# A change to a kernel

A Trainium2 kernel in raw Bass. Each change is traced through the code before it is run; then its result is given, and at the end why.

## The inputs

From the reference program:

~~~python
kernel_name = 'mk_conv_preact_d1_conv_nhwc768_r2_8650c2'
_drawn_inputs = setup_inputs
def setup_inputs(seed: int=0):
    np.random.seed(seed)
    _w = jnp.asarray
    def _rec_inputs():
        import jax
        import jax.numpy as jnp
        _gk = jax.random.key(seed)
        x = -0.0002221 + 1 * jax.random.normal(jax.random.fold_in(_gk, 1), (8, 32, 32, 384), jnp.float32)
        return x
    x = _rec_inputs()
    def _L0_conv_setup():
        import jax, jax.numpy as jnp
        import numpy as np
        DIM = 384
        NUM_BLOCKS = 4
        BLOCK = DIM // NUM_BLOCKS
        SCALE = 0.02
        def _block_mul(t, w):
            return jnp.einsum('...bd,bdk->...bk', t, w)
        key = jax.random.key(seed)
        ks = jax.random.split(key, 7)
        x = jax.random.normal(ks[0], (8, 32, 32, DIM), dtype=jnp.float32)
        w1 = SCALE * jax.random.normal(ks[1], (2, NUM_BLOCKS, BLOCK, BLOCK), dtype=jnp.float32)
        b1 = SCALE * jax.random.normal(ks[2], (2, NUM_BLOCKS, BLOCK), dtype=jnp.float32)
        w2 = SCALE * jax.random.normal(ks[3], (2, NUM_BLOCKS, BLOCK, BLOCK), dtype=jnp.float32)
        b2 = SCALE * jax.random.normal(ks[4], (2, NUM_BLOCKS, BLOCK), dtype=jnp.float32)
        lim = 1.0 / np.sqrt(DIM)
        bias_w = jax.random.uniform(ks[5], (DIM, DIM), minval=-lim, maxval=lim, dtype=jnp.float32)
        bias_b = jax.random.uniform(ks[6], (DIM,), minval=-lim, maxval=lim, dtype=jnp.float32)
        return {'x': x, 'w1': w1, 'b1': b1, 'w2': w2, 'b2': b2, 'bias_w': bias_w, 'bias_b': bias_b}
    _L0_conv_all = _L0_conv_setup()
    _L0_conv_in = {k: v for k, v in _L0_conv_all.items() if k in ('w1', 'b1', 'w2', 'b2', 'bias_w', 'bias_b')}
    del _L0_conv_all
    return {'x': x, 'L0_conv_w1': _L0_conv_in['w1'], 'L0_conv_b1': _L0_conv_in['b1'], 'L0_conv_w2': _L0_conv_in['w2'], 'L0_conv_b2': _L0_conv_in['b2'], 'L0_conv_bias_w': _L0_conv_in['bias_w'], 'L0_conv_bias_b': _L0_conv_in['bias_b']}
def setup_inputs(seed=0):
    import zlib
    import numpy as np
    out = dict(_drawn_inputs(seed))
    spreads = {}
    factors = {'L0_conv_b1': 8.0}
    for name, (base, spread) in spreads.items():
        noise = np.random.default_rng([zlib.crc32(name.encode()), seed]).standard_normal(out[name].shape)
        drawn = base * np.exp(spread * noise) if base else spread * noise
        out[name] = jnp.asarray(drawn.astype(out[name].dtype))
    for name, factor in factors.items():
        out[name] = (out[name] * factor).astype(out[name].dtype)
    return out
~~~

## The kernel

This version passes the check below. Parts that the changes do not touch are left out, as marked.

~~~python
import numpy as np
import concourse.bass as bass
from concourse import mybir
from contextlib import ExitStack
BATCHES, SIDE, CH = 8, 32, 384
# ... lines 6 to 12 stand in the diff
def fourier_tables():
    w = np.arange(SIDE)
    width = np.zeros((2, 4, SIDE, 2, 2, 2, 16))
    for kind in range(2):
        for j in range(2):
            first = kind == 0 and j == 0
            for kw in range(17):
                c = np.cos(2 * np.pi * kw * w / SIDE) / ROOT
                s = -np.sin(2 * np.pi * kw * w / SIDE) / ROOT
                t = width[kind, 2 * j:2 * j + 2]
                half = np.sqrt(0.5)
                if kw in (0, 16):
                    x = kw // 16
                    if first:
# ... lines 27 to 51 left out
    rows = height.reshape(SIDE, TILES, 2, 2)
# ... lines 53 to 74 left out
    back = width.copy()
    back[..., 0:15] *= 2
    width = width.reshape(2, 128, 2, 64)
    back = back.reshape(2, 128, 2, 64)
    inv = np.zeros((3, 128, 128))
    for n, (kind, odd) in enumerate(((0, 0), (1, 0), (1, 1))):
        r, i = back[kind, :, 0].T, back[kind, :, 1].T
        inv[n] = np.concatenate([i, r] if odd else [r, i])
    const = np.zeros((2, TILES, 2, 2))
    for t in range(TILES):
        got = width[0 if t == 0 else 1].sum(0).reshape(2, 2, 2, 16)[..., 15]
        const[:, t] = np.where(np.abs(got) < 1e-9, 0, got)
# ... lines 87 to 102 stand in the diff
Z_EVAC = 2.0 ** -7
H_EVAC = 1 / H_SCALE
# ... lines 105 to 111 stand in the diff
    TAB16[_name] = (TAB16W, TAB16W + _wide)
    TAB16W += _wide
def constants():
    width, hgt, xf, xi, inv, const = fourier_tables()
    own, block3 = group_tables()
    tab = np.zeros((128, TABW))
    tab16 = np.zeros((128, TAB16W))
# ... lines 119 to 121 left out
    put("width", width.reshape(2, 128, 128).transpose(1, 0, 2))
# ... lines 123 to 125 left out
    put("heightT", H_SCALE * np.concatenate([hgt[0].T, hgt[1].T], axis=1))
# ... lines 127 to 147 left out
    return tab, np.stack([high, low], axis=1), marks.astype(np.float16)
def spectral_block_kernel(nc, x, w1, b1, b1h, w2, w2t, b2, bias_wt, bias_b, tab_d, tab16_d, marks_d, out):
# ... lines 150 to 154 left out
    AX = mybir.AxisListType
    ctx = ExitStack()
    with ctx:
        def sb(name, shape, dt=f32):
            return ctx.enter_context(nc.sbuf_tensor(name, shape, dt))
        def sem(name):
# ... lines 161 to 167 stand in the diff
        r = sb("r", [128, 2, 9, CH], f16)
        rho = sb("rho", [128, 2, BLOCKS, 2, 2, 512], f16)
        rhoX = sb("rhoX", [128, 2, BLOCKS, 2, 32], f16)
        g = sb("g", [128, TILES, CH])
        tab = sb("tab", [128, TABW])
        tab16 = sb("tab16", [128, 2, TAB16W], f16)
        w1R = sb("w1R", [128, 2, BLOCKS, 2, BC], f16)
        w1I = sb("w1I", [128, 2, BLOCKS, 2, BC], f16)
# ... lines 176 to 193 stand in the diff
        peaks1 = sb("peaks1", [128, 2])
        peaks2 = sb("peaks2", [128, 3])
        power = sb("power", [128, 2])
# ... lines 197 to 202 left out
        def view(buf, at, rows, *dims):
            n = int(np.prod(dims))
            names = "abcd"[:len(dims)]
            flat = buf[0:rows, :, :].rearrange("k t c -> k (t c)")[:, at:at + n]
            return flat.rearrange(f"k ({' '.join(names)}) -> k {' '.join(names)}", **dict(zip(names, dims)))
        w1raw = view(o_sb, 0, 128, BLOCKS, 2, BC)
        biasraw = view(o_sb, 768, 128, 3, CH)
        w2raw = view(o_sb, 1920, 128, BLOCKS, 2, BC)
        w2f = view(g, 0, 128, BLOCKS, 4, BC)
        w2T = view(g, 1536, BC, BLOCKS, 2, BC + 3)
        banks = [ctx.enter_context(nc.psum_tensor(f"bank{i}", [128, 512], f32)) for i in range(8)]
# ... lines 214 to 219 stand in the diff
        tables_in = sem("tables_in")
        w1_in = sem("w1_in")
# ... lines 222 to 227 left out
        w1r_ready = sem("w1r_ready")
# ... lines 229 to 240 left out
        y_prod = sem("y_prod")
        y_raw = sem("y_raw")
        y_sq = sem("y_sq")
        mean_prod = sem("mean_prod")
        var_prod = sem("var_prod")
        dve_step = sem("dve_step")
        std_ready = sem("std_ready")
# ... lines 248 to 253 stand in the diff
        spec_prod = sem("spec_prod")
        spec_sum = sem("spec_sum")
# ... lines 256 to 258 left out
        rhoh_ready = sem("rhoh_ready")
        rhol_ready = sem("rhol_ready")
        rhoB_ready = sem("rhoB_ready")
        g_prod = sem("g_prod")
        gr_ready = sem("gr_ready")
        gi_ready = sem("gi_ready")
# ... lines 265 to 271 stand in the diff
            return tab16[0:rows, :, TAB16[name][0]:TAB16[name][1]]
        width = T("width").rearrange("k (a m) -> k a m", a=2)
        height = T("height").rearrange("k s (a m) -> k s a m", a=2)
        heightT = T("heightT").rearrange("k s (a m) -> k s a m", a=2)
# ... lines 276 to 282 stand in the diff
        def w1_loads():
            for q in range(3):
# ... lines 285 to 288 left out
        def b1_loads():
            yield b1s[:, 0:2, :], b1h.rearrange("(o h) n -> o h n", o=1).to_broadcast([128, 2, CH])
            for ri in range(2):
                yield b1s[64 * ri:64 * ri + 64, 2, :], b1[ri].rearrange("(o b) n -> o (b n)", o=1).to_broadcast([64, CH])
# ... lines 293 to 306 left out
        def mark_loads():
            for blk in range(BLOCKS):
# ... lines 309 to 315 stand in the diff
            return rho[0:BC, s, 2 * half:2 * half + 2, :, :, :].rearrange("k b a x m -> k (b a) x m")[:, :, 0, t:512:4]
        def rho_blocks(s, half):
            return rho[0:BC, s, 2 * half:2 * half + 2, :, :, :].rearrange("k b a x (c p) -> k (b a) x c p", p=16)
        def rho_x(s, j, bank):
            bs = slice(2 * (j - 8), 2 * (j - 8) + 2)
            src = bank[0:BC, 0:264].rearrange("k (c m) -> k c m", m=66)
            ab = rho[0:BC, s, bs, :, :, :].rearrange("k b a x m -> k (b a x m)")[:, 15:4096:16].rearrange("k (c m) -> k c m", m=64)
            return ab, rhoX[0:BC, s, bs, :, 15:32:16].rearrange("k b a m -> k (b a) m"), src[:, :, 0:64], src[:, :, 64:66]
# ... lines 324 to 329 left out
        def _(sp):
            def load(b, p):
                for h in range(2):
                    sp.dma_start(x_sb[p][:, 4 * h:4 * h + 4, :].rearrange("p t c -> p (t c)"),
                                 x[b, :, h * 4 * CH:(h + 1) * 4 * CH]).then_inc(x_loaded[p][h], 16)
            sp.dma_start(tab[:, 0:WIDTH_COLS], tab_d[:, 0:WIDTH_COLS]).then_inc(width_in, 16)
            load(0, 0)
            sp.dma_start(b1small[:, :], b1.rearrange("a b n -> (a b) n")).then_inc(w1_in, 16)
            sp.wait_ge(w1_zeroed, 1)
            for dst, src in w1_loads():
                sp.dma_start(dst, src).then_inc(w1_in, 16)
            sp.dma_start(tab[:, WIDTH_COLS:TABW], tab_d[:, WIDTH_COLS:TABW]).then_inc(consts_in, 16)
            sp.wait_ge(zeroed, N_ZERO)
            with nc.allow_non_contiguous_dma(reason="one column of 96 per block"):
                for dst, src in w2_loads():
                    sp.dma_start(dst, src).then_inc(w2_in, 16)
            for dst, src in bias_loads():
                sp.dma_start(dst, src).then_inc(bias_in, 16)
            sp.dma_start(tab16[:, :, :], tab16_d).then_inc(tables_in, 16)
            for dst, src in b1_loads():
                sp.dma_start(dst, src).then_inc(b1_in, 16)
            load(1, 1)
            for dst, src in mark_loads():
                sp.dma_start(dst, src).then_inc(marks_in, 16)
            def store(b):
                for h in range(2):
# ... lines 356 to 365 stand in the diff
                sp.wait_ge(stored[h], 16 * BATCHES + 16)
        @block.tensor
        def _(pe):
            def mm(o, lhsT, rhs, start, stop, **kw):
# ... lines 370 to 412 stand in the diff
                        pe.wait_ge(zh_ready, 9 * b + u - 2)
                        pe.wait_ge(zl_ready, 9 * b + u - 2)
                    bank = b_bank[u % 3]
                    if u < 8:
                        t, half = u // 2, u % 2
                        for k in range(2):
                            blk = 2 * half + k
                            K = 128 if blk < 3 else BC
                            o = bank[:, 192 * k:192 * k + 192]
                            for part, w in ((0, w1R), (1, w1I)):
                                S = [y[p][0:K, s, blk, part, t:512:4] for s in range(2)]
                                W = [w[0:K, s, blk, :, :].rearrange("k a n -> k (a n)") for s in range(2)]
                                last = mm3(o, S, W, part == 0, part == 1)
                    else:
                        for part in range(2):
                            for blk in range(BLOCKS):
                                K = 128 if blk < 3 else BC
                                S = [y[p][0:K, s, blk, :, :].rearrange("k a n -> k (a n)")[:, 15:1024:16] for s in range(2)]
                                W = [w1R[0:K, s, blk, part, :] for s in range(2)]
                                last = mm3(bank[64 * part:64 * part + 64, 96 * blk:96 * blk + 96], S, W, True, True)
                    last.then_inc(z_prod, 1)
            def p3(b, u, first):
                if first and u == 0:
                    pe.wait_ge(tables_in, 16)
                    pe.wait_ge(w2_forms, 2)
                if u == 0:
                    pe.wait_ge(gr_ready, 8 * b + 8)
                elif u == 1:
                    pe.wait_ge(gi_ready, 8 * b + 8)
                elif u == 2:
                    pe.wait_ge(gi_ready, 8 * b + 6)
                else:
                    pe.wait_ge(spec_sum, 9 * b + u - 2)
                pe.wait_ge(zh_ready, 9 * b + u + 1)
                pe.wait_ge(zl_ready, 9 * b + u + 1)
                rows = 96 if u in (6, 7) else 128
# ... lines 449 to 466 stand in the diff
                            last = mm3(bank[0:BC, 128 * c:128 * c + 128], [r[0:K, s, j, BC * c:BC * c + BC] for s in range(2)],
                                       [heightT[0:K, s, j // 6, :] for s in range(2)], True, True)
                    else:
                        for c in range(2):
                            blk = 2 * (j - 8) + c
                            last = mm3(bank[0:BC, 132 * c:132 * c + 132], [r[:, s, 8, BC * blk:BC * blk + BC] for s in range(2)],
                                       [xi[:, s, :] for s in range(2)], True, True)
                    last.then_inc(rho_prod, 1)
            def c2_bias(b, p, gi, first):
                if first and gi == 0:
# ... lines 477 to 480 left out
                elif gi % 2:
                    pe.wait_ge(gr_ready, 8 * b + 8 + (gi - 3) + 2)
# ... lines 483 to 487 left out
            def c2_rho(b, gi, first):
# ... lines 489 to 492 left out
                bank = c_bank[gi % 3]
                for blk in range(BLOCKS):
                    parts = [(bank[:, BC * blk:BC * blk + BC], rho[:, :, blk, ri, part, 128 * q:128 * q + 128], ri, 2 * part + ri) for ri in range(2)]
                    if gi == 1:
                        parts += [(bank[0:32, BC * blk:BC * blk + BC], rhoX[:, :, blk, ri, :], ri, ri) for ri in range(2)]
                    for o, S, ri, w in parts:
                        K = BC + 3 if ri == 0 else BC
                        mm(o, S[0:K, 0], w2s[0:K, 0, blk, w, :], False, False, skip_group_check=True)
                        mm(o, S[0:K, 0], w2s[0:K, 1, blk, w, :], False, False, skip_group_check=True)
                        last = mm(o, S[0:BC, 1], w2s[0:BC, 0, blk, w, :], False, blk == BLOCKS - 1 and o is parts[-1][0], skip_group_check=True)
                last.then_inc(g_prod, 1)
            def p6(b):
                for t in range(TILES):
                    if t >= 3:
                        pe.wait_ge(o_ready, 8 * b + 8 + t - 2)
                    pe.wait_ge(gr_ready, 8 * b + 8 + 2 * (t // 2) + 2)
                    pe.wait_ge(gi_ready, 8 * b + 8 + 2 * (t // 2) + 2)
                    mm(b_bank[t % 3][:, 0:CH], inv[:, 0 if t == 0 else 1 + t % 2, :], g[:, t, :], True, True).then_inc(o_prod, 1)
            def image(b, p, more=True, first=False):
# ... lines 512 to 523 stand in the diff
                pe.wait_ge(rhol_ready, 10 * b + 10)
                for gi in range(8):
                    if gi >= 3:
                        c2_bias(b, p, gi, first)
                    if gi == 1:
                        pe.wait_ge(rhoB_ready, 4 * b + 4)
                    c2_rho(b, gi, first)
                    if gi == 1 and more:
                        mean(b + 1)
                    if gi == 3 and more:
# ... lines 534 to 540 stand in the diff
                for blk in range(BLOCKS):
                    M = BC + 3 if k == 0 else BC
                    last = mm(c_bank[k][0:M, 96 * blk:96 * blk + 96], w2T[:, blk, k, 0:M], w2raw[0:BC, blk, 1, :], True, True)
                last.then_inc(w2_prod, 1)
# ... lines 545 to 547 left out
            image(0, 0, first=True)
            with pe.Fori(1, BATCHES - 2, 2) as b:
                for p in range(2):
                    image(b + p, 1 - p)
            image(BATCHES - 1, 1, more=False)
        @block.gpsimd
        def _(pool):
# ... lines 555 to 559 left out
            def all_peak(own, over_all):
                nc.gpsimd.partition_all_reduce(over_all, own, 128, bass.bass_isa.ReduceOp.max).then_inc(peak_reduced, 1)
            pool.wait_ge(peak_ready, 1)
            all_peak(extreme[:, 0:2], peaks1[:, :])
# ... lines 564 to 567 left out
            do(nc.gpsimd.tensor_scalar(w2f[0:BC, :, 1, :], w2raw[0:BC, :, 1, :], -1.0, None, ALU.mult))
            do(nc.gpsimd.tensor_scalar(w2f[BC:BC + 3, :, 0, :], w2raw[BC:BC + 3, :, 0, :], rowscale[BC:BC + 3, :], None, ALU.mult))
            pool.wait_ge(second_largest, 2)
            do(nc.gpsimd.tensor_copy(extreme[BC:BC + 3, 4:5], extreme[BC:BC + 3, 2:3]))
            do(nc.gpsimd.memset(extreme[BC:BC + 3, 2:3], 0.0))
            pool.wait_ge(s1_ready, 1)
            do(nc.gpsimd.tensor_tensor(extreme[:, 2:5], extreme[:, 2:5], coef[:, 2:5], ALU.mult))
            do(nc.gpsimd.tensor_scalar(extreme[:, 3:5], extreme[:, 3:5], s1[:, :], None, ALU.mult))
            all_peak(extreme[:, 2:5], peaks2[:, :])
        @block.scalar
# ... lines 578 to 599 stand in the diff
                bank = c_bank[(2 * q) % 3]
                nc.scalar.activation(g[0:64, 2 * q, :], bank[0:64, 0:CH], ACT.Copy, scale=unscale[0:64, :]).then_inc(gr_ready, 1)
                nc.scalar.activation(g[64:128, 2 * q + 1, :], bank[64:128, 0:CH], ACT.Copy, scale=unscale[64:128, :]).then_inc(gr_ready, 1)
            def r_high(b, u):
                rows = 96 if u in (6, 7) else 128
                act.wait_ge(spec_sum, 9 * b + u + 1)
                nc.scalar.activation(r[0:rows, 0, u, :], rsum[0:rows, u, :], ACT.Relu).then_inc(rh_ready, 1)
            def weight_high(dst, src, scale, ready):
                nc.scalar.activation(dst[0], src, ACT.Copy, scale=scale).then_inc(ready, 1)
            def copy_b(b):
                act.wait_ge(rhoh_ready, 10 * b + 8)
                for half in range(2):
                    v = rho_blocks(0, half)
                    nc.scalar.activation(v[:, :, 1, :, 0:15], v[:, :, 0, :, 0:15], ACT.Copy).then_inc(rhoB_ready, 1)
            def image(b, p, more=True, first=False):
                for u in range(9):
                    act.wait_ge(z_prod, 9 * b + u + 1)
# ... lines 617 to 623 stand in the diff
                        act.wait_ge(s2_ready, 1)
                        weight_high(*bias_parts, bias_ready)
                    if first and m == 4:
# ... lines 627 to 633 stand in the diff
                    if j < 8:
                        nc.scalar.activation(rho_ab(0, j), bank[0:BC, :].rearrange("k (c m) -> k c m", m=128), ACT.Copy, scale=H_EVAC).then_inc(rhoh_ready, 1)
                    else:
                        xab, xc, src_ab, src_c = rho_x(0, j, bank)
                        nc.scalar.activation(xc, src_c, ACT.Copy, scale=H_EVAC)
                        nc.scalar.activation(xab, src_ab, ACT.Copy, scale=H_EVAC).then_inc(rhoh_ready, 1)
                copy_b(b)
                if more:
                    square(b + 1, 0)
                    square(b + 1, 1)
# ... lines 644 to 650 stand in the diff
                    y_high(b + 1, 1 - p, 0)
                    y_high(b + 1, 1 - p, 1)
# ... lines 653 to 674 stand in the diff
                for p in range(2):
                    image(b + p, 1 - p)
            image(BATCHES - 1, 1, more=False)
        @block.vector
        def _(dve):
            def stat(b, k):
                dve.wait_ge(dve_step, NSTEP * b + k)
            def step(ins):
# ... lines 683 to 739 stand in the diff
            def spectrum_sum(b, u):
                rows = 96 if u in (6, 7) else 128
                dve.wait_ge(spec_prod, 9 * b + u + 1)
                nc.vector.scalar_tensor_tensor(out=rsum[0:rows, u, :], in0=c_bank[u % 3][0:rows, 0:CH], scalar=H_EVAC,
                                               in1=b1s[0:rows, 2 if u == 8 else u % 2, :], op0=ALU.mult, op1=ALU.add).then_inc(spec_sum, 1)
            def r_low(b, u):
                rows = 96 if u in (6, 7) else 128
                dve.wait_ge(spec_sum, 9 * b + u + 1)
                dve.wait_ge(rh_ready, 9 * b + u + 1)
                nc.vector.scalar_tensor_tensor(out=r[0:rows, 1, u, :], in0=rsum[0:rows, u, :], scalar=0.0, in1=r[0:rows, 0, u, :],
                                               op0=ALU.max, op1=ALU.subtract).then_inc(rl_ready, 1)
            def g_imag(b, q):
                dve.wait_ge(g_prod, 8 * b + 2 * q + 2)
                bank = c_bank[(2 * q + 1) % 3]
                nc.vector.tensor_scalar(g[64:128, 2 * q, :], bank[0:64, 0:CH], unscale[0:64, :], None, ALU.mult).then_inc(gi_ready, 1)
                nc.vector.tensor_scalar(g[0:64, 2 * q + 1, :], bank[64:128, 0:CH], unscale[64:128, :], None, ALU.mult).then_inc(gi_ready, 1)
            def image(b, p, more=True, first=False):
                for u in range(9):
# ... lines 758 to 781 stand in the diff
                        if j == 8:
                            dve.wait_ge(rhol_ready, 10 * b + 8)
                        xab, xc, src_ab, src_c = rho_x(1, j, bank)
                        hab, hc, _, _ = rho_x(0, j, bank)
                        low(xc, src_c, H_EVAC, hc)
                        low(xab, src_ab, H_EVAC, hab).then_inc(rhol_ready, 1)
# ... lines 788 to 790 left out
                if more:
                    channel_means(b + 1)
                g_imag(b, 0)
                if more:
                    moments(b + 1)
                g_imag(b, 1)
                if more:
                    scales(b + 1)
                    y_low(b + 1, 1 - p, 0)
                    y_low(b + 1, 1 - p, 1)
# ... lines 801 to 807 stand in the diff
                    if t % 4 == 0:
                        dve.wait_ge(stored[t // 4], 16 * b + 16)
                    bank = b_bank[t % 3]
                    nc.vector.tensor_tensor(o_sb[:, t, 0:288].rearrange("p (i q) -> p i q", q=3), bank[:, 0:288].rearrange("p (i q) -> p i q", q=3),
                                            x_sb[p][:, t, :].rearrange("p (i q) -> p i q", q=4)[:, :, 0:3], ALU.add)
                    nc.vector.tensor_tensor(o_sb[:, t, 288:384].rearrange("p (i c) -> p i c", c=3), bank[:, 288:384].rearrange("p (i c) -> p i c", c=3),
# ... lines 814 to 820 stand in the diff
            nc.vector.memset(mg[:, :], 0.0).then_inc(stored[0], 16)
            nc.vector.memset(nt[:, :], 0.0).then_inc(stored[1], 16)
# ... lines 823 to 827 left out
            def scale_of(k, peaks, out):
                dve.wait_ge(peak_reduced, k + 1)
                do(nc.vector.tensor_reduce(power[:, k:k + 1], peaks, AX.X, ALU.max))
# ... lines 831 to 835 left out
            def first_scale():
                dve.wait_ge(zeroed, N_ZERO)
# ... lines 838 to 841 left out
                nc.vector.tensor_tensor(extreme[:, 0:2], extreme[:, 0:2], coef[:, 0:2], ALU.mult).then_inc(peak_ready, 1)
                scale_of(0, peaks1[:, :], s1[:, :])
                nc.vector.tensor_copy(nt[:, 1:2], s1[:, :]).then_inc(s1_ready, 1)
# ... lines 845 to 847 left out
            def weight_low(dst, src, scale, ready):
                dve.wait_ge(ready, 1)
                low(dst[1], src, scale, dst[0]).then_inc(ready, 1)
            def second_forms():
# ... lines 852 to 857 left out
                nc.vector.tensor_tensor(w2f[0:BC, :, 3, :], w2raw[0:BC, :, 0, :], v_bank[0:BC], ALU.subtract).then_inc(w2_forms, 1)
                nc.vector.tensor_scalar(w2f[BC:BC + 3, :, 2, :], w2raw[BC:BC + 3, :, 1, :], rowscale[BC:BC + 3, :], None, ALU.mult).then_inc(w2_forms, 1)
            def largest_weight():
                dve.wait_ge(w2_forms, 2)
                nc.vector.tensor_reduce(extreme[0:BC + 3, 2:3], w2f[0:BC + 3, :, :, :], AX.XYZ, ALU.max, apply_absolute_value=True).then_inc(second_largest, 1)
            def largest_bias():
                dve.wait_ge(bias_in, 16 * N_BIAS)
                nc.vector.tensor_reduce(extreme[:, 3:4], biasraw[:, :, :], AX.XY, ALU.max, apply_absolute_value=True).then_inc(second_largest, 1)
            def second_scales():
                scale_of(1, peaks2[:, :], s2[:, :])
                do(nc.vector.scalar_tensor_tensor(out=s12h[:, :], in0=s1[:, :], scalar=0.5, in1=s2[:, :], op0=ALU.mult, op1=ALU.mult))
                do(nc.vector.tensor_scalar(sbias[:, :], s12h[:, :], 1 / Y_SCALE, None, ALU.mult))
                do(nc.vector.tensor_copy(w2scale[:, :], s2[:, :]))
                do(nc.vector.tensor_copy(w2scale[96:128, :], s12h[96:128, :]))
                nc.vector.reciprocal(unscale[:, :], s12h[:, :]).then_inc(s2_ready, 1)
# ... lines 873 to 884 stand in the diff
                    image(b + p, 1 - p)
            image(BATCHES - 1, 1, more=False)
def rows_of_tiles():
    return np.array([[h for q in (2 * t, 2 * t + 1) for h in ((0, SIDE // 2) if q == 0 else (q, SIDE - q))] for t in range(TILES)])
def kernel(x, L0_conv_w1, L0_conv_b1, L0_conv_w2, L0_conv_b2, L0_conv_bias_w, L0_conv_bias_b):
    import concourse.bacc as bacc
    from concourse.bass_utils import run_bass_kernel_spmd
    rows = rows_of_tiles()
    x = np.asarray(x)
    order = np.array([[96 * ct + 3 * i + q if q < 3 else 288 + 3 * i + ct for i in range(32) for q in range(4)] for ct in range(3)]).ravel()
    xt = x[:, rows.T][..., order]
    xt = np.ascontiguousarray(xt.transpose(0, 1, 3, 2, 4)).reshape(BATCHES, 128, TILES * CH)
# ... lines 897 to 916 left out
~~~

## The check

Each version is built for the chip and then run in the instruction-level simulator with its race detector on. The run must end, and the outputs must be finite and agree with the reference within bounds. A version can fail by a data race, a semaphore race, a deadlock, NaN or inf, wrong values, a read of memory that it has not written, or a refusal by the build. The simulator fills memory that was never written with NaN and refuses most reads of bytes that still belong to an earlier tile.

## Change 1, to the kernel above

~~~diff
--- before.py
+++ after.py
@@ -6,7 +6,8 @@
 BLOCKS, BC = 4, 96
 GROUP = 12
 TILES = 8
-KT = 4
+NT = 3
+KT = NT + 1
 PIX = SIDE * SIDE
 GN_EPS = 1e-5
 ROOT = float(np.sqrt(SIDE))
@@ -87,16 +88,13 @@
     return width, hgt.reshape(2, 128, 128), xf.reshape(128, 128), xi.reshape(128, 132), inv, const.reshape(64)
 def group_tables():
     own = np.zeros((128, 128))
-    block3 = np.zeros((BC, 2, 128))
+    block3 = np.zeros((128, 128))
     for a in range(128):
         for b in range(128):
             if a % 4 < 3 and b % 4 < 3 and (a // 4 * 3 + a % 4) // GROUP == (b // 4 * 3 + b % 4) // GROUP:
                 own[a, b] = 1 / GROUP
-    for n in range(BC):
-        for m in range(BC):
-            if n % 32 // 4 == m % 32 // 4:
-                block3[n, 0, 4 * (m % 32) + 3] = 1 / GROUP
-                block3[n, 1, m] = 1 / GROUP
+            if a % 4 == 3 and b % 4 == 3 and a // 16 == b // 16:
+                block3[a, b] = 1 / GROUP
     return own, block3
 Y_SCALE = 64.0
 H_SCALE = 32.0
@@ -105,7 +103,7 @@
 W_TOP = 8.0
 TAB, TAB16 = {}, {}
 TABW = TAB16W = 0
-for _name, _wide in (("width", 256), ("inv", 384), ("own", 128), ("block3", 256), ("const", 64), ("rowscale", 1), ("coef", 5)):
+for _name, _wide in (("width", 256), ("inv", 384), ("own", 128), ("block3", 128), ("const", 64), ("rowscale", 1), ("coef", 5)):
     TAB[_name] = (TABW, TABW + _wide)
     TABW += _wide
 for _name, _wide in (("height", 256), ("xf", 128), ("xi", 132), ("heightT", 256)):
@@ -161,7 +159,7 @@
             return ctx.enter_context(nc.semaphore(name))
         x_sb = [sb(f"x_sb{p}", [128, TILES, CH]) for p in range(2)]
         o_sb = sb("o_sb", [128, TILES, CH])
-        yraw = sb("yraw", [128, KT, 2, 512])
+        yraw = sb("yraw", [128, NT, 2, 512])
         y = [sb(f"y{p}", [128, 2, KT, 2, 512], f16) for p in range(2)]
         z = sb("z", [128, 2, 9, CH], f16)
         rsum = sb("rsum", [128, 9, CH])
@@ -176,18 +174,18 @@
         biasw = sb("biasw", [128, 2, 3, CH], f16)
         w2s = sb("w2s", [128, 2, BLOCKS, 4, BC], f16)
         b1s = sb("b1s", [128, 3, CH])
-        sumsq = sb("sumsq", [128, KT])
-        mc = sb("mc", [128, KT])
-        xs1 = sb("xs1", [128, KT, 64])
-        xs2 = sb("xs2", [128, KT, 64])
-        sX = sb("sX", [128, KT])
-        mg = sb("mg", [128, KT])
-        dev = sb("dev", [128, KT])
-        qv = sb("qv", [128, KT])
-        var = sb("var", [128, KT])
-        std_t = sb("std_t", [128, KT])
-        rstd = sb("rstd", [128, KT])
-        nt = sb("nt", [128, KT])
+        sumsq = sb("sumsq", [128, NT])
+        mc = sb("mc", [128, NT + 1])
+        xs1 = sb("xs1", [128, NT, 64])
+        xs2 = sb("xs2", [128, NT, 64])
+        sX = sb("sX", [128, NT])
+        mg = sb("mg", [128, NT])
+        dev = sb("dev", [128, NT])
+        qv = sb("qv", [128, NT + 1])
+        var = sb("var", [128, NT])
+        std_t = sb("std_t", [128, NT])
+        rstd = sb("rstd", [128, NT])
+        nt = sb("nt", [128, NT])
         junk = sb("junk", [128, 960])
         extreme = sb("extreme", [128, 5])
         b1small = sb("b1small", [2 * BLOCKS, BC])
@@ -214,6 +212,7 @@
         y_bank = banks[0:2]
         b_bank = banks[2:5]
         c_bank = banks[5:8]
+        rho_bank = [*b_bank, y_bank[1]]
         x_loaded = [[sem(f"x_loaded{p}{h}") for h in range(2)] for p in range(2)]
         width_in = sem("width_in")
         consts_in = sem("consts_in")
@@ -248,6 +247,7 @@
         scale_ready = sem("scale_ready")
         yh_ready = sem("yh_ready")
         yl_ready = sem("yl_ready")
+        y3_ready = sem("y3_ready")
         z_prod = sem("z_prod")
         zh_ready = sem("zh_ready")
         zl_ready = sem("zl_ready")
@@ -265,7 +265,9 @@
         o_prod = sem("o_prod")
         o_ready = sem("o_ready")
         stored = [sem(f"stored{h}") for h in range(2)]
-        NSTEP = 20
+        Y_ITEMS = 2 * NT
+        MEANS, MOMENTS, VAR_READ, CENTRED = 4, 14, 15, 22
+        NSTEP = 22
         def T(name, rows=128):
             if name in TAB:
                 return tab[0:rows, TAB[name][0]:TAB[name][1]]
@@ -276,7 +278,7 @@
         xf, xi = T("xf"), T("xi")
         inv = T("inv").rearrange("k (a m) -> k a m", a=3)
         own = T("own")
-        block3 = T("block3", rows=BC).rearrange("k (a m) -> k a m", a=2)
+        block3 = T("block3")
         const = T("const")
         rowscale = T("rowscale")
         coef = T("coef")
@@ -309,7 +311,7 @@
                 yield rho[BC:BC + 3, 0, blk, 0, :, :].rearrange("k a m -> k (a m)"), marks_d[:, 0:1024]
                 yield rhoX[BC:BC + 3, 0, blk, 0, :], marks_d[:, 1024:1056]
         N_W1, N_B1, N_W2, N_BIAS, N_MARK = (len(list(loads())) for loads in (w1_loads, b1_loads, w2_loads, bias_loads, mark_loads))
-        N_ZERO = 7
+        N_ZERO = 6
         WIDTH_COLS = 256
         def rho_ab(s, j):
             t, half = j // 2, j % 2
@@ -356,10 +358,19 @@
                     sp.wait_ge(o_ready, 8 * b + 8 + 4 * h + 4)
                     sp.dma_start(out[b, :, h * 4 * CH:(h + 1) * 4 * CH],
                                  o_sb[:, 4 * h:4 * h + 4, :].rearrange("p t c -> p (t c)")).then_inc(stored[h], 16)
+            def block3_rows(b, p):
+                for c in range(NT):
+                    sp.wait_ge(yh_ready, NT * b + c + 1)
+                    sp.wait_ge(yl_ready, NT * b + c + 1)
+                    sp.dma_start(y[p][32 * c:32 * c + 32, :, NT, :, :].rearrange("k s a n -> k s (a n)"),
+                                 y[p][3:128:4, :, c, :, :].rearrange("k s a n -> k s (a n)")).then_inc(y3_ready, 16)
+            block3_rows(0, 0)
             with sp.Fori(0, BATCHES - 3, 2) as b:
                 for p in range(2):
+                    block3_rows(b + p + 1, 1 - p)
                     store(b + p)
                     load(b + p + 2, p)
+            block3_rows(BATCHES - 1, 1)
             for p in range(2):
                 store(BATCHES - 2 + p)
             for h in range(2):
@@ -370,43 +381,42 @@
                 return nc.tensor.matmul(o, lhsT, rhs, start=start, stop=stop, **kw)
             def p1(b, p, m, first=False):
                 ct, h = m // 2, m % 2
-                rows = 128 if ct < 3 else BC
                 if m >= 2 or not first:
-                    pe.wait_ge(y_raw, 8 * b + m - 1)
+                    pe.wait_ge(y_raw, Y_ITEMS * b + m - 1)
                 if m == 0 and not first:
-                    pe.wait_ge(dve_step, NSTEP * (b - 1) + 13)
+                    pe.wait_ge(dve_step, NSTEP * (b - 1) + VAR_READ)
                 if ct == 0:
                     pe.wait_ge(x_loaded[p][h], (b - p) * 8 + 16)
                 for i in range(4):
                     t = 4 * h + i
-                    src = x_sb[p][:, t, 128 * ct:128 * ct + 128] if ct < 3 else x_sb[p][:, t, 3:CH:4]
-                    last = mm(y_bank[h][0:rows, 128 * i:128 * i + 128], src, width[:, 0 if t == 0 else 1, :], True, True)
+                    src = x_sb[p][:, t, 128 * ct:128 * ct + 128]
+                    last = mm(y_bank[h][:, 128 * i:128 * i + 128], src, width[:, 0 if t == 0 else 1, :], True, True)
                 last.then_inc(y_prod, 1)
             def group_mean(src, at):
-                mm(y_bank[0][:, at + 3:at + 4], block3[:, 1, :], src[0:BC, 3:4], True, True)
-                mm(y_bank[0][:, at:at + 3], own, src[:, 0:3], True, False)
-                return mm(y_bank[0][:, at:at + 3], block3[:, 0, :], src[0:BC, 3:4].to_broadcast([BC, 3]), False, True)
+                mm(y_bank[0][:, at:at + NT], own, src[:, 0:NT], True, False)
+                return mm(y_bank[0][:, at:at + NT], block3, src[:, NT:NT + 1].to_broadcast([128, NT]), False, True)
             def mean(b):
-                pe.wait_ge(y_raw, 8 * b + 8)
-                pe.wait_ge(dve_step, NSTEP * b + 3)
+                pe.wait_ge(y_raw, Y_ITEMS * (b + 1))
+                pe.wait_ge(dve_step, NSTEP * b + MEANS)
                 group_mean(mc, 0).then_inc(mean_prod, 1)
             def variance(b):
-                pe.wait_ge(dve_step, NSTEP * b + 12)
+                pe.wait_ge(dve_step, NSTEP * b + MOMENTS)
                 group_mean(qv, 8).then_inc(var_prod, 1)
             def mm3(o, S, W, start, stop, **kw):
                 mm(o, S[0], W[0], start, False, **kw)
                 mm(o, S[0], W[1], False, False, **kw)
                 return mm(o, S[1], W[0], False, stop, **kw)
             def c1(b, p, first):
-                pe.wait_ge(yh_ready, 4 * b + 2)
-                pe.wait_ge(yl_ready, 4 * b + 2)
+                pe.wait_ge(yh_ready, NT * b + 2)
+                pe.wait_ge(yl_ready, NT * b + 2)
                 if first:
                     pe.wait_ge(w1r_ready, 2)
                     pe.wait_ge(w1i_ready, 4)
                 for u in range(9):
                     if u == 1:
-                        pe.wait_ge(yh_ready, 4 * b + 4)
-                        pe.wait_ge(yl_ready, 4 * b + 4)
+                        pe.wait_ge(yh_ready, NT * b + 3)
+                        pe.wait_ge(yl_ready, NT * b + 3)
+                        pe.wait_ge(y3_ready, 16 * NT * (b + 1))
                     if u < 3:
                         pe.wait_ge(o_ready, 8 * b + (7, 8, 6)[u])
                     else:
@@ -449,18 +459,21 @@
                 table = xf if u == 8 else height[:, :, u // 6, :]
                 mm3(c_bank[u % 3][0:rows, 0:CH], [table[:, s, 0:rows] for s in range(2)],
                     [z[:, s, u, :] for s in range(2)], True, True).then_inc(spec_prod, 1)
-            def p4(b):
+            def p4(b, more):
                 for j in range(10):
-                    if j < 3:
+                    if j == 3:
+                        if more:
+                            pe.wait_ge(y_raw, Y_ITEMS * (b + 2))
+                    elif j < 3:
                         pe.wait_ge(zh_ready, 9 * b + 7 + j)
                         pe.wait_ge(zl_ready, 9 * b + 7 + j)
                     else:
-                        pe.wait_ge(rhoh_ready, 10 * b + j - 2)
-                        pe.wait_ge(rhol_ready, 10 * b + j - 2)
+                        pe.wait_ge(rhoh_ready, 10 * b + j - 3)
+                        pe.wait_ge(rhol_ready, 10 * b + j - 3)
                     if j < 9:
                         pe.wait_ge(rh_ready, 9 * b + j + 1)
                         pe.wait_ge(rl_ready, 9 * b + j + 1)
-                    bank = b_bank[j % 3]
+                    bank = rho_bank[j % 4]
                     if j < 8:
                         K = 96 if j >= 6 else 128
                         for c in range(4):
@@ -512,12 +525,11 @@
                 c1(b, p, first)
                 p3(b, 0, first)
                 p3(b, 1, first)
-                for m in range(8):
-                    if more:
+                for m in range(7):
+                    if more and m < Y_ITEMS:
                         p1(b + 1, 1 - p, m)
-                    if m < 7:
-                        p3(b, m + 2, first)
-                p4(b)
+                    p3(b, m + 2, first)
+                p4(b, more)
                 for gi in range(3):
                     c2_bias(b, p, gi, first)
                 pe.wait_ge(rhoh_ready, 10 * b + 10)
@@ -534,7 +546,7 @@
                         variance(b + 1)
                 p6(b)
             pe.wait_ge(width_in, 16)
-            for m in range(8):
+            for m in range(Y_ITEMS):
                 p1(0, 0, m, first=True)
             pe.wait_ge(w2_in, 16 * N_W2)
             for k in range(2):
@@ -578,22 +590,21 @@
         def _(act):
             def y_copy(b, m):
                 ct, h = m // 2, m % 2
-                rows = 128 if ct < 3 else BC
-                act.wait_ge(y_prod, 8 * b + m + 1)
-                nc.scalar.activation(yraw[0:rows, ct, :, 256 * h:256 * h + 256].rearrange("k a (t m) -> k t a m", t=4),
-                                     y_bank[h][0:rows, :].rearrange("k (t a m) -> k t a m", t=4, a=2), ACT.Copy).then_inc(y_raw, 1)
+                act.wait_ge(y_prod, Y_ITEMS * b + m + 1)
+                nc.scalar.activation(yraw[:, ct, :, 256 * h:256 * h + 256].rearrange("k a (t m) -> k t a m", t=4),
+                                     y_bank[h][:, :].rearrange("k (t a m) -> k t a m", t=4, a=2), ACT.Copy).then_inc(y_raw, 1)
             def square(b, ct):
-                act.wait_ge(y_raw, 8 * b + 2 * ct + 2)
+                act.wait_ge(y_raw, Y_ITEMS * b + 2 * ct + 2)
                 if ct:
-                    act.wait_ge(y_sq, 4 * b + ct)
+                    act.wait_ge(y_sq, NT * b + ct)
                 nc.scalar.activation(junk[:, :].rearrange("k (a m) -> k a m", m=15),
                                      yraw[:, ct, :, :].rearrange("k a (c m) -> k (a c) m", m=16)[:, :, 0:15],
                                      ACT.Square, accum_out=sumsq[:, ct:ct + 1]).then_inc(y_sq, 1)
             def std(b):
-                act.wait_ge(dve_step, NSTEP * b + 13)
+                act.wait_ge(dve_step, NSTEP * b + VAR_READ)
                 nc.scalar.activation(std_t[:, :], var[:, :], ACT.Sqrt).then_inc(std_ready, 1)
             def y_high(b, p, ct):
-                act.wait_ge(dve_step, NSTEP * b + 20)
+                act.wait_ge(dve_step, NSTEP * b + CENTRED)
                 nc.scalar.activation(y[p][:, 0, ct, :, :], yraw[:, ct, :, :], ACT.Copy, scale=rstd[:, ct:ct + 1]).then_inc(yh_ready, 1)
             def g_real(b, q):
                 act.wait_ge(g_prod, 8 * b + 2 * q + 1)
@@ -617,7 +628,7 @@
                     nc.scalar.activation(z[:, 0, u, :], b_bank[u % 3][:, 0:CH], ACT.Copy, scale=Z_EVAC).then_inc(zh_ready, 1)
                 r_high(b, 0)
                 for m in range(8):
-                    if more:
+                    if more and m < Y_ITEMS:
                         y_copy(b + 1, m)
                     r_high(b, m + 1)
                     if first and m == 1:
@@ -627,7 +638,7 @@
                         weight_high(*w2_parts, w2_ready)
                 for j in range(10):
                     act.wait_ge(rho_prod, 10 * b + j + 1)
-                    bank = b_bank[j % 3]
+                    bank = rho_bank[j % 4]
                     if j == 8:
                         act.wait_ge(rhoh_ready, 10 * b + 8)
                         act.wait_ge(rhol_ready, 10 * b + 8)
@@ -644,7 +655,6 @@
                 g_real(b, 0)
                 if more:
                     square(b + 1, 2)
-                    square(b + 1, 3)
                 g_real(b, 1)
                 if more:
                     std(b + 1)
@@ -653,22 +663,22 @@
                 g_real(b, 2)
                 if more:
                     y_high(b + 1, 1 - p, 2)
-                    y_high(b + 1, 1 - p, 3)
                 g_real(b, 3)
             act.wait_ge(zeroed, N_ZERO)
-            nc.scalar.activation(std_t[:, :], sumsq[:, :], ACT.Copy).then_inc(gr_ready, 8)
-            for m in range(8):
+            nc.scalar.activation(std_t[:, :], sumsq[:, :], ACT.Sqrt).then_inc(gr_ready, 8)
+            for m in range(Y_ITEMS):
                 y_copy(0, m)
-            for ct in range(KT):
+            for ct in range(NT):
                 square(0, ct)
             act.wait_ge(s1_ready, 1)
             weight_high(*w1_parts, w1r_ready)
-            act.wait_ge(w1r_ready, 2)
             for s in range(2):
+                act.wait_ge(w1r_ready, s + 1)
                 nc.scalar.activation(w1I[:, s, :, 1, :], w1R[:, s, :, 0, :], ACT.Copy).then_inc(w1i_ready, 1)
                 nc.scalar.activation(w1I[:, s, :, 0, :], w1R[:, s, :, 1, :], ACT.Copy, scale=-1.0).then_inc(w1i_ready, 1)
-            std(0)
-            for ct in range(KT):
+                if s == 0:
+                    std(0)
+            for ct in range(NT):
                 y_high(0, 0, ct)
             image(0, 0, first=True)
             with act.Fori(1, BATCHES - 2, 2) as b:
@@ -683,57 +693,60 @@
                 ins.then_inc(dve_step, 1)
             def xcols():
                 return yraw[:, :, :, :].rearrange("k c a m -> k c (a m)")[:, :, 15:1024:16]
-            constb = const.rearrange("k (o m) -> k o m", o=1).to_broadcast([128, KT, 64])
+            constb = const.rearrange("k (o m) -> k o m", o=1).to_broadcast([128, NT, 64])
             def bc(a):
-                return a[:, :].rearrange("k (c o) -> k c o", o=1).to_broadcast([128, KT, 64])
+                return a[:, 0:NT].rearrange("k (c o) -> k c o", o=1).to_broadcast([128, NT, 64])
             def low(out, value, factor, high):
                 return nc.vector.scalar_tensor_tensor(out=out, in0=value, scalar=factor, in1=high, op0=ALU.mult, op1=ALU.subtract)
             def channel_means(b):
-                dve.wait_ge(y_raw, 8 * b + 8)
+                dve.wait_ge(y_raw, Y_ITEMS * (b + 1))
                 step(nc.vector.tensor_tensor(xs1[:, :, :], xcols(), constb, ALU.mult))
                 stat(b, 1)
-                step(nc.vector.tensor_reduce(mc[:, :], xs1[:, :, :], AX.X, ALU.add))
+                step(nc.vector.tensor_reduce(mc[:, 0:NT], xs1[:, :, :], AX.X, ALU.add))
                 stat(b, 2)
-                step(nc.vector.tensor_scalar(mc[:, :], mc[:, :], 1.0 / PIX, None, ALU.mult))
+                step(nc.vector.tensor_scalar(mc[:, 0:NT], mc[:, 0:NT], 1.0 / PIX, None, ALU.mult))
                 stat(b, 3)
+                step(nc.vector.tensor_reduce(mc[:, NT:NT + 1], mc[:, 0:NT], AX.X, ALU.add))
                 step(nc.vector.tensor_tensor(xs1[:, :, :], bc(mc), constb, ALU.mult))
-                stat(b, 4)
+                stat(b, 5)
                 step(nc.vector.tensor_tensor(xs1[:, :, :], xcols(), xs1[:, :, :], ALU.subtract))
-                stat(b, 5)
+                stat(b, 6)
                 step(nc.vector.tensor_tensor(xs2[:, :, :], xs1[:, :, :], xs1[:, :, :], ALU.mult))
-                stat(b, 6)
+                stat(b, 7)
                 step(nc.vector.tensor_reduce(sX[:, :], xs2[:, :, :], AX.X, ALU.add))
             def moments(b):
-                stat(b, 7)
-                dve.wait_ge(y_sq, 4 * b + 4)
+                stat(b, 8)
+                dve.wait_ge(y_sq, NT * (b + 1))
                 step(nc.vector.scalar_tensor_tensor(out=sX[:, :], in0=sumsq[:, :], scalar=2.0, in1=sX[:, :], op0=ALU.mult, op1=ALU.add))
                 dve.wait_ge(mean_prod, b + 1)
-                step(nc.vector.tensor_copy(mg[:, :], y_bank[0][:, 0:4]))
-                stat(b, 9)
-                step(nc.vector.tensor_tensor(dev[:, :], mc[:, :], mg[:, :], ALU.subtract))
+                step(nc.vector.tensor_copy(mg[:, :], y_bank[0][:, 0:NT]))
                 stat(b, 10)
+                step(nc.vector.tensor_tensor(dev[:, :], mc[:, 0:NT], mg[:, :], ALU.subtract))
+                stat(b, 11)
                 step(nc.vector.tensor_tensor(dev[:, :], dev[:, :], dev[:, :], ALU.mult))
-                stat(b, 11)
-                step(nc.vector.scalar_tensor_tensor(out=qv[:, :], in0=sX[:, :], scalar=1.0 / PIX, in1=dev[:, :], op0=ALU.mult, op1=ALU.add))
+                stat(b, 12)
+                step(nc.vector.scalar_tensor_tensor(out=qv[:, 0:NT], in0=sX[:, :], scalar=1.0 / PIX, in1=dev[:, :], op0=ALU.mult, op1=ALU.add))
+                stat(b, 13)
+                step(nc.vector.tensor_reduce(qv[:, NT:NT + 1], qv[:, 0:NT], AX.X, ALU.add))
             def scales(b):
                 dve.wait_ge(var_prod, b + 1)
-                step(nc.vector.tensor_scalar(var[:, :], y_bank[0][:, 8:12], GN_EPS, None, ALU.add))
+                step(nc.vector.tensor_scalar(var[:, :], y_bank[0][:, 8:8 + NT], GN_EPS, None, ALU.add))
                 dve.wait_ge(std_ready, b + 1)
                 step(nc.vector.reciprocal(rstd[:, :], std_t[:, :]))
-                stat(b, 14)
+                stat(b, 16)
                 step(nc.vector.tensor_tensor(nt[:, :], rstd[:, :], rstd[:, :], ALU.mult))
-                stat(b, 15)
+                stat(b, 17)
                 step(nc.vector.tensor_tensor(nt[:, :], nt[:, :], var[:, :], ALU.mult))
-                stat(b, 16)
+                stat(b, 18)
                 step(nc.vector.tensor_scalar(nt[:, :], nt[:, :], -0.5, 1.5, ALU.mult, ALU.add))
-                stat(b, 17)
+                stat(b, 19)
                 step(nc.vector.scalar_tensor_tensor(out=rstd[:, :], in0=rstd[:, :], scalar=Y_SCALE, in1=nt[:, :], op0=ALU.mult, op1=ALU.mult))
                 step(nc.vector.tensor_tensor(xs1[:, :, :], bc(mg), constb, ALU.mult))
-                stat(b, 19)
+                stat(b, 21)
                 step(nc.vector.tensor_tensor(xcols(), xcols(), xs1[:, :, :], ALU.subtract))
             def y_low(b, p, ct):
-                dve.wait_ge(dve_step, NSTEP * b + 20)
-                dve.wait_ge(yh_ready, 4 * b + ct + 1)
+                dve.wait_ge(dve_step, NSTEP * b + CENTRED)
+                dve.wait_ge(yh_ready, NT * b + ct + 1)
                 flat = "k a m -> k (a m)"
                 low(y[p][:, 1, ct, :, :].rearrange(flat), yraw[:, ct, :, :].rearrange(flat), rstd[:, ct:ct + 1],
                     y[p][:, 0, ct, :, :].rearrange(flat)).then_inc(yl_ready, 1)
@@ -758,24 +771,25 @@
                     dve.wait_ge(z_prod, 9 * b + u + 1)
                     dve.wait_ge(zh_ready, 9 * b + u + 1)
                     low(z[:, 1, u, :], b_bank[u % 3][:, 0:CH], Z_EVAC, z[:, 0, u, :]).then_inc(zl_ready, 1)
-                    if first and u == 4:
-                        largest_bias()
+                    if first and u == 1:
+                        largest_weight()
+                    if first and u == 5:
+                        second_scales()
                 if first:
-                    second_scales()
                     scale_b1()
                 spectrum_sum(b, 0)
                 for u in range(1, 9):
                     spectrum_sum(b, u)
                     r_low(b, u - 1)
-                    if first and u == 4:
+                    if first and u == 3:
                         weight_low(*bias_parts, bias_ready)
-                    if first and u == 7:
+                    if first and u == 6:
                         weight_low(*w2_parts, w2_ready)
                 r_low(b, 8)
                 for j in range(10):
                     dve.wait_ge(rho_prod, 10 * b + j + 1)
                     dve.wait_ge(rhoh_ready, 10 * b + j + 1)
-                    bank = b_bank[j % 3]
+                    bank = rho_bank[j % 4]
                     if j < 8:
                         low(rho_ab(1, j), bank[0:BC, :].rearrange("k (c m) -> k c m", m=128), H_EVAC, rho_ab(0, j)).then_inc(rhol_ready, 1)
                     else:
@@ -801,7 +815,6 @@
                 g_imag(b, 2)
                 if more:
                     y_low(b + 1, 1 - p, 2)
-                    y_low(b + 1, 1 - p, 3)
                 g_imag(b, 3)
                 for t in range(TILES):
                     dve.wait_ge(o_prod, 8 * b + t + 1)
@@ -814,7 +827,7 @@
                                             x_sb[p][:, t, 3:CH:4].rearrange("p (c i) -> p i c", c=3), ALU.add).then_inc(o_ready, 1)
             nc.vector.memset(w1raw[:, :, :, :], 0.0).then_inc(w1_zeroed, 1)
             for a in (w2T[:, :, 0, BC:BC + 3], w2raw[96:99, :, :, :], w2f[96:99, :, :, :], rhoX[0:BC, :, :, :, :],
-                      yraw[96:128, 3, :, :], extreme[:, :], sumsq[:, :]):
+                      extreme[:, :], sumsq[:, :]):
                 nc.vector.memset(a, 0.0).then_inc(zeroed, 1)
             nc.vector.memset(qv[:, :], 0.0).then_inc(o_ready, 8)
             nc.vector.memset(dev[:, :], 0.0).then_inc(gi_ready, 8)
@@ -873,12 +886,12 @@
             first_scale()
             channel_means(0)
             moments(0)
+            largest_bias()
             weight_low(*w1_parts, w1r_ready)
             scales(0)
-            for ct in range(KT):
+            for ct in range(NT):
                 y_low(0, 0, ct)
             second_forms()
-            largest_weight()
             image(0, 0, first=True)
             with dve.Fori(1, BATCHES - 2, 2) as b:
                 for p in range(2):
~~~

### Trace

1. Hunks in order.
- `NT = 3`, `KT = NT + 1`; `block3` becomes 128×128; TAB width 256→128.
- `yraw` and the statistics tiles shrink to NT columns; `mc` and `qv` have NT+1.
- `rho_bank` adds `y_bank[1]`; new `y3_ready`; step constants; `N_ZERO` 7→6.
- SP gains `block3_rows`, an SBUF-to-SBUF DMA into `y[p]` tile 3.
- PE: p1 over 6 items, `group_mean`, c1 waits, p4 with four banks.
- ACT: `y_copy`, `square`, `std`, `y_high`, startup order, dummy Sqrt.
- DVE: renumbered statistics, moved `largest_bias`, `largest_weight`, `second_scales` and weight lows.

2. Does tile 3 hold the same rows? The old source was `x_sb[p][:, t, 3:CH:4]`, whose row n is column 4n+3. The DMA copies `y[p][3:128:4, :, c]` into rows 32c to 32c+31: row 32c+i comes from column 128c+4i+3 = 4(32c+i)+3. The match is exact. Both halves s=0,1 are copied, shape [32, 2, 1024] each side. The partition step of 4 sits in dim 0; the one-row rule in the Trainium skill's SBUF page is for compute engines, while its DMA rule objects only to partition steps in later dims. Inner runs are contiguous.

3. Are the group statistics equal? Host order puts channel 288+3i+ct at row 4i+3 of tile ct. A group of 12 is i//4, so row//16: four rows times three tiles. `block3[a, b]` has 1/12 where both rows are 3 mod 4 and a//16 agrees, and its operand is `mc[:, NT]`, the sum over the three tiles. The broadcast gives that mean to all NT columns. `own` is zero on those rows. Each row's mean and variance therefore comes from exactly one table, and Sqrt sees a variance plus eps everywhere.

4. Does `put("block3", ...)` still fit? That line is left out. The visible `put("width", width.reshape(2, 128, 128).transpose(1, 0, 2))` gives a 3-D array to a 256-column slot, so `put` flattens by itself; a 128×128 array fits 128 columns. The exact left-out call is not visible.

5. Step count for one image. channel_means: multiply 1, reduce 2, scale 3, `mc[:, NT]` 4, xs1 5, subtract 6, square 7, sX 8. moments: sX 9, mg 10, dev 11, square 12, qv 13, qv sum 14. scales: var 15, reciprocal 16, 17, 18, 19, rstd 20, xs1 21, xcols 22. This gives `MEANS, MOMENTS, VAR_READ, CENTRED = 4, 14, 15, 22` and `NSTEP = 22`. Each dependent read waits: `stat(b, 3)` before step 4, `stat(b, 5)` before 6, `stat(b, 8)` before 9, `stat(b, 13)` before 14, `stat(b, 21)` before 22. Step 5 overwrites xs1 after the wait on 3, past reduce 2. `mc` of the next image is written after moments waited `mean_prod`.

6. PSUM bits in `group_mean`: `own` starts, `block3` accumulates in the same columns. At 8, the new start clears the bits of columns 0 to 2 as well, as the PSUM page of the Trainium skill describes, but those were copied at step 10 and variance waits for 14. Closed.

7. p1 with six items. Item m of image b waits `y_raw >= 6b + m - 1`. For b=1, m=0: 5, so item 4 of image 0 left bank 0. m=1: 6, item 5 left bank 1. m=5: 10, item 3 left bank 1. m=0 also waits step 15, the last DVE read of `y_bank[0]`.

8. Can p4 clobber `y_bank[1]`? Banks by j: b0,b1,b2,y1,b0,b1,b2,y1,b0,b1. j<3 waits zh/zl 9b+7+j, the last c1 users u=6,7,8. j=3 waits `y_raw >= 6(b+2)`: at b=0, 12, so all copies of image 1 are out. With `more` false no new p1 ran, and the previous image's j=7 was drained before PE passed its `rhol_ready` wait. j=4 waits 10b+1, j=7 waits 10b+4, j=9 waits 10b+6: each is the evacuation of j−4, and both rhoh and rhol are waited. The DVE read follows rhoh, so ACT and DVE do not meet on a bank. The next p1 item 1 follows the wait for 10b+10. ACT and DVE index `rho_bank[j % 4]` alike. p6 starts after that same wait, so b_bank is free.

9. `y3_ready`: three DMAs per image add 48. PE waits `16 * NT * (b + 1)`: 48, 96, ..., 384, each a full total, so partial increments cannot meet it. Could image b+1's DMAs add early? They need `yh_ready` of b+1, which needs `var_prod` issued by PE after c1(b) passed its wait. No. u=0 reads blocks 0 and 1 with wait 3b+2; u=1, the first to read block 3, has the 3b+3 and y3 waits. u=8 follows.

10. DMA against reuse of y. Image b+1 writes the buffer read by c1(b−1); its yh wait descends from PE work in image b, and the skill's TensorE page says matmuls complete in program order. Reads by the DMA precede `y_high(b+3)` through c1(b+1)'s wait. Rows 96–127 of tile 3 are never written, but K is BC for blk 3.

11. Does SP block? `block3_rows(0, 0)` follows every startup load, and none of those waits for yh. In the loop, `block3_rows(b + p + 1, 1 - p)` needs y_high/y_low of the next image, which precede p6 of this one; `store(b + p)` needs p6. Trips b=0,2,4 copy images 1 to 6, then image 7 into y[1], then stores 6 and 7. No image is missed, and parity agrees.

12. Startup. zeroed gets w2T, w2raw, w2f, rhoX, extreme, sumsq: 6, matching `N_ZERO`. Sqrt of zero sumsq is zero and std_t is rewritten. ACT publishes w1r at 1, copies s=0 (written by ACT itself, waited), then std(0) waits step 15. DVE runs weight_low (needs 1) before scales(0), reads var, then waits std_ready. ACT's s=1 wait for 2 is already satisfiable. No cycle.

13. Moved first-image work. largest_bias waits `bias_in`, whose SP load has no later dependency. largest_weight at u=1 plus largest_bias make second_largest 2; Pool then reduces, DVE resumes at u=5. Pool has no visible wait on z. bias weight: ACT m=1 follows r_high(2), needing spec_sum 3; DVE reaches its u=3 wait after four sums. w2: ACT m=4 follows r_high(5), spec_sum 6; DVE waits at u=6. Both progress. largest_weight's read of w2f, aliasing g, comes before g_real writes, as s2_ready follows largest_weight. Does `do` depend on trace order? Its body is left out; no printed line indicates a conflict.

14. y_copy of b+1 writes yraw after p1, which follows c1(b)'s `yl_ready >= 3b+3`; so y_low's reads are over. square counts: NT*b+ct; moments(b) waits 3(b+1), all three.

15. No fault found. The riskiest new access is the DMA into tile 3, read by c1 from u=1; `pe.wait_ge(y3_ready, 16 * NT * (b + 1))` closes it. The second, p4's j=3 write to `y_bank[1]`, is closed by `pe.wait_ge(y_raw, Y_ITEMS * (b + 2))`. The version should pass; residual doubt lies in the left-out `put` and `do` lines.

Verdict before the run: it passes the check (chance of passing: 86 in 100).

### Result

The version passed the check.

## Why change 1 passed

A near version deadlocked:

~~~text
DeadlockException: Deadlock detected!
simulate(): machine quiescent with 28 timeline(s) still parked — deadlock:
  core 0 I-282: parked on SemWait { wait: SyncWait { sync_type: semaphore, id: 135, ant_name: Some("yh_ready"), wait_mode: sem_ge_imm, wait_value: Some(2), wait_reg: None }, receive_overhead_ns: 12 }
  core 0 I-3284: parked on SemWait { wait: SyncWait { sync_type: semaphore, id: 122, ant_name: Some("second_largest"), wait_mode: sem_ge_imm, wait_value: Some(2), wait_reg: None }, receive_overhead_ns: 35 }
[cut]
~~~

From that version to this one:

~~~diff
--- before.py
+++ after.py
@@ -671,11 +671,12 @@
             for ct in range(NT):
                 square(0, ct)
-            std(0)
             act.wait_ge(s1_ready, 1)
             weight_high(*w1_parts, w1r_ready)
-            act.wait_ge(w1r_ready, 2)
             for s in range(2):
+                act.wait_ge(w1r_ready, s + 1)
                 nc.scalar.activation(w1I[:, s, :, 1, :], w1R[:, s, :, 0, :], ACT.Copy).then_inc(w1i_ready, 1)
                 nc.scalar.activation(w1I[:, s, :, 0, :], w1R[:, s, :, 1, :], ACT.Copy, scale=-1.0).then_inc(w1i_ready, 1)
+                if s == 0:
+                    std(0)
             for ct in range(NT):
                 y_high(0, 0, ct)
~~~

The easiest place to break was the startup order on ScalarE and VectorE. VectorE runs `weight_low(*w1_parts, w1r_ready)` before `scales(0)`, and that call waits for `w1r_ready` at 1, which only ScalarE's `weight_high(*w1_parts, w1r_ready)` supplies. `std(0)` waits for `dve_step` at `VAR_READ`, 15, the first step of `scales(0)`.

The near version put `std(0)` ahead of `weight_high`. ScalarE then waited for step 15, VectorE for `w1r_ready`, and neither could move. The message's wait on `yh_ready` at 2 matches c1's `pe.wait_ge(yh_ready, NT * b + 2)` for image 0, and the wait on `second_largest` at 2 matches Pool, since `largest_weight()` sits inside the first image. Both are downstream; the printed part of the message shows neither side of the cycle, but the printed code forces it.

This version issues `std(0)` after `weight_high` and the s=0 copies, whose wait for 1 ScalarE itself meets. The rule comes from the code: a wait must not precede, on its own queue, the increment its producer needs. The `act.wait_ge(w1r_ready, s + 1)` edit alone is not what breaks the cycle. The old kernel also had `weight_high` before `std(0)`.

The trace in hindsight. The forecast was right. Step 12 decided it: it followed ScalarE publishing `w1r_ready` at 1, VectorE's `weight_low`, then `scales(0)`, and found no cycle, which is the cycle the near version hit. The recounts hold: 22 steps, six zeroed increments, `y3_ready` from 48 to 384, p4 waits of 10b+1, 10b+4 and 10b+6. Step 15 named the tile 3 DMA and p4's use of `y_bank[1]` as riskiest and not the startup order, where the near version broke. Steps 4 and 13 rested on the left-out `put` and `do` lines; the pass settles those doubts for the simulator, while a chip run is not run.

To carry over. When startup work is moved between two in-order engine queues, check that no wait is placed ahead of the instruction whose increment the awaited engine needs first, as with `std(0)` and `weight_high` here.
